# A change to a kernel

A Trainium2 kernel in raw Bass. Each change is traced through the code before it is run; then its result is given, and at the end why.

## The inputs

The reference program's inputs, by name, type and shape:

~~~text
L0_attn_x: float32 [1, 4096, 512]
L0_attn_w_qkv: float32 [1536, 512]
L0_attn_w_out: float32 [512, 512]
L0_attn_w_c1: float32 [128, 512]
L0_attn_w_c2: float32 [1, 128]
L0_ffn_w_gate: int8 [512, 2048]
L0_ffn_w_up: int8 [512, 2048]
L0_ffn_w_down: int8 [2048, 512]
L0_ffn_s_gate: float32 [2048]
L0_ffn_s_up: float32 [2048]
L0_ffn_s_down: float32 [512]
~~~

## The kernel

This version passes the check below. Parts that the changes do not touch are left out, as marked.

~~~python
from contextlib import ExitStack
import concourse.bass as bass
from concourse import mybir
F32 = mybir.dt.float32
F16 = mybir.dt.float16
BF16 = mybir.dt.bfloat16
I32 = mybir.dt.int32
ALU = mybir.AluOpType
ACT = mybir.ActivationFunctionType
AX = mybir.AxisListType
P = 128
EMB = 512
HEADS = 16
HEAD_DIM = EMB // HEADS
HALF = HEAD_DIM // 2
WINDOW = 64
# ... lines 17 to 19 left out
KC = EMB // P
TILE = 512
NB = TILE // P
HG = 4
NG = HEADS // HG
STEPS = NB * NG
X1_SCALE = 2.0 ** 10
PROB_BITS = 14
MASKED = -(2.0 ** 120)
EXPONENT_BITS = 0x7F800000
assert STEPS == INTER // P and WINDOW * 2 == P
def done(kind, instruction, steps=1):
    instruction.then_inc(kind[0], steps)
def wait(kind, eng, tile, n):
    sem, per_tile = kind
    value = tile * per_tile + (n + 1)
    if isinstance(value, int) and value <= 0:
        return
    eng.wait_ge(sem, value)
def free_view(ap, dims, offset=0):
    return bass.AP(ap.tensor, ap.offset + offset, [list(ap.ap[0])] + [list(d) for d in dims])
def build(nc, x, xT, w_qkvT, w_outT, w_gate, w_up, w_down, s_gate, s_up, s_down, rope, mask_mid, mask_first, unit,
# ... lines 42 to 47 left out
    with ctx:
        def sb(name, shape, dt):
            return ctx.enter_context(nc.sbuf_tensor(name, shape, dt))
        def sem(name):
            return ctx.enter_context(nc.semaphore(name))
# ... lines 53 to 78 left out
        qkT = sb("qkT", [P, 2 * NB + 1, HEADS, P], F16)
        v_own = sb("v_own", [P, NB, HEADS, 2, HEAD_DIM], F16)
        v_cross = sb("v_cross", [P, NB + 1, HEADS, 2, HEAD_DIM], F16)
        probs = sb("probs", [P, 2, HG, P], F32)
        row_sum = sb("row_sum", [P, 2, HG], F32)
# ... lines 84 to 86 left out
        inv_sum = sb("inv_sum", [P, 2, HG], F32)
# ... lines 88 to 97 left out
        x_rows = qkT[:, 0:2, :, :].rearrange("p s h c -> p (s h c)").bitcast(F32).rearrange("p (b n) -> p b n", b=NB)
# ... lines 99 to 101 left out
        split_flat = [fuse[:, :, :, :].rearrange("p s a t -> p (s a t)")[:, at * 2 * TILE:at * 2 * TILE + 2 * HEADS * P]
                      for at in SPLIT_AT]
        qk_split = [flat.rearrange("p (z h r d) -> p z h r d", z=2, h=HEADS, r=4) for flat in split_flat]
        x1_split = qkT[:, 2:4, :, :].rearrange("p s h c -> p (s h c)").rearrange("p (b z n) -> p b z n", b=NB, z=2)
        o_rows = v_own[:, :, :, :, :].rearrange("p b h z d -> p (b h z d)").bitcast(F32)\
            .rearrange("p (b n) -> p b n", b=NB)
        def halves(rows):
            return rows.bitcast(F16).rearrange("p (z h c) -> p z h c", z=2, h=HG)
        xT_slots = [halves(xT_sb[:, i, :, :].rearrange("p k t -> p (k t)")) for i in range(NB)]
        y_slots = [halves(y[:, i, :]) for i in range(2)]
        wu_slots = [wu[:, i, 0:2 * HG * P].rearrange("p (z h c) -> p z h c", z=2, h=HG) for i in range(2)]
# ... lines 113 to 120 left out
        S_BANKS, O_BANK = (4, 6, 5), 7
# ... lines 122 to 126 left out
        DOWN_BANKS = (5, 7)
        def ev(name, per_tile):
            return sem(name), per_tile
        v_done = ev("v_done", NB)
        qk_done = ev("qk_done", NB)
        scores_done = ev("scores_done", STEPS)
        pv_done = ev("pv_done", STEPS)
        gate_done = ev("gate_done", STEPS)
        up_done = ev("up_done", STEPS)
        down_done = ev("down_done", NB)
        proj_done = ev("proj_done", NB)
        v_high = ev("v_high", NB)
        qk_high = ev("qk_high", 4 * NB)
        fuse_high = ev("fuse_high", STEPS)
        exp_done = ev("exp_done", STEPS)
        probs_high = ev("probs_high", STEPS)
        tanh_done = ev("tanh_done", STEPS)
        x1_high = ev("x1_high", NB)
        k_carried = ev("k_carried", 1)
        tables_scaled = ev("tables_scaled", 1)
# ... lines 147 to 152 stand in the diff
        fused = ev("fused", STEPS)
        fuse_low = ev("fuse_low", STEPS)
        sum_inverted = ev("sum_inverted", STEPS)
        probs_ready = ev("probs_ready", STEPS)
        probs_low = ev("probs_low", STEPS)
        v_low = ev("v_low", NB)
        o_kept = ev("o_kept", STEPS // 2)
        down_read = ev("down_read", NB)
        ln2_chain = ev("ln2_chain", 4 * NB)
        y_ready = ev("y_ready", NB)
        proj_read = ev("proj_read", NB)
        ln1_chain = ev("ln1_chain", 3 * NB)
        x1_ready = ev("x1_ready", NB)
        x1_low = ev("x1_low", NB)
        x1_moved = ev("x1_moved", NB)
        rstd2 = ev("rstd2", NB)
        rstd1 = ev("rstd1", NB)
        xmax_found = ev("xmax_found", 1)
        xmax_spread = ev("xmax_spread", 1)
        scale_chain = ev("scale_chain", 8)
# ... lines 173 to 179 stand in the diff
        passed = sem("passed")
        tables_in = sem("tables_in")
        rows_in = sem("rows_in")
        first_rows_in = sem("first_rows_in")
        y_moved = [sem(f"y_moved{i}") for i in range(2)]
        wout_in, wffn_in, const_in, sdown_in = sem("wout_in"), sem("wffn_in"), sem("const_in"), sem("sdown_in")
        wq_even_in = [sem(f"wq_even_in{k}") for k in range(KC)]
        wq_odd_in, wv_in = sem("wq_odd_in"), sem("wv_in")
        setup = sem("setup")
        SETUP_MAXIMA = KC + 1 + NB + 2
        pool_setup = sem("pool_setup")
        v_setup = sem("v_setup")
        v_spread = sem("v_spread")
        V_SETUP_STEPS = 9
        next_xT_in = sem("next_xT_in")
        consts_ready = sem("consts_ready")
        sdown_scaled = sem("sdown_scaled")
        fuse_inverted = sem("fuse_inverted")
        raw_const = y[:, :, :].rearrange("p a n -> p (a n)")
# ... lines 199 to 208 stand in the diff
            wait(xT_in[j], eng, a, 15)
        def qk_banks(j, ffn):
            even, odd = (2 * (j % 2), 2 * (j % 2) + 1) if ffn else FIRST_QK_BANKS[j]
            return bank32[even], bank32[odd]
        def v_bank(j, ffn):
            return bank32[(V_BANKS if ffn else FIRST_V_BANKS)[j]]
        def proj_bank(j, ffn):
            return bank32[j if ffn else FIRST_PROJ_BANKS[j]]
        def s_bank(s, ffn):
            return bank32[S_BANKS[s % 3] if ffn or s >= 3 else FIRST_S_BANKS[s]]
        def split_place(s, ffn):
            return xT_slots[s % 2] if ffn else (y_slots + wu_slots)[s % 4]
        def probsT_place(s, ffn):
            return (xT_slots[2:] + y_slots)[s % 4] if ffn else x1_slots[s % NB]
        def wait_probsT(eng, a, s, ffn):
            if ffn:
                wait(probsT_in[s % 4], eng, a - 1, 16 * (s // 4 + 1) - 1)
            else:
                eng.wait_ge(first_probsT_in[s % NB], 16 * (s // NB + 1))
        def wait_v_cross(eng, a, j):
            wait(v_cross_in[j], eng, a, 31)
# ... lines 230 to 235 left out
        def low_operands(j, i, ffn):
            z, odd = i // 2, i % 2
            part = slice(odd * HALF, (odd + 1) * HALF)
            twice = slice(2, 4) if z == 0 else slice(1, 4, 2)
            exact = free_view(rope_place(j, ffn)[2 * odd], [[HALF, HEADS], [0, 2], [1, HALF]], z * EMB // 2)
            high = free_view(qk_split[j % 2][:, z, 0, 0, part], [[P, HEADS], [0, 2], [1, HALF]])
            return qk_split[j % 2][:, z, :, twice, part], exact, high
        def probs_place(s, ffn):
            if ffn or s % 4 < 2:
                return probs[:, s % 2, :, :]
            return ffn_tmp[:, s % 2, :].rearrange("p (h c) -> p h c", h=HG)
        def bodies(eng, first, body):
            first()
            with eng.Fori(1, NT - 1) as t:
# ... lines 250 to 254 left out
        def _(sp):
            def load_xT(a, j, ffn=True):
                wait(*((pv_done, sp, a - 1, STEPS - 1) if ffn else (v_done, sp, a - 1, j)))
                src = xT.rearrange("(k p) s -> p k s", p=P)[:, :, bass.ds(a * TILE + j * P, P)]
                sp.dma_start(xT_sb[:, j, :, :], src).then_inc(xT_in[j][0], 16)
            def load_tables(a):
                wait(rope_read, sp, a - 1, NB - 1)
                src = rope[bass.ds(a * TILE, TILE), :].rearrange("(b p) c -> p b c", p=P)
                sp.dma_start(tables[:, :, :, :].rearrange("p b c i -> p b (c i)"), src).then_inc(tables_in, 16)
            def turn_qk(a, j):
                if j == 2 and not (isinstance(a, int) and a == 0):
                    for half in range(2):
                        wait_x1T(sp, a - 1, half)
                        sp.sem_inc(passed, 1)
                if j < 2:
                    wait(x1_moved, sp, a - 1, 2 * j + 1)
                    sp.sem_inc(passed, 1)
                wait(qk_low, sp, a, j)
                sp.sem_inc(passed, 1)
# ... lines 274 to 287 stand in the diff
                    sp.dma_start(v_cross[part, b, :, :, :].rearrange("p h z d -> p (h z d)"),
                                 v_own[part, j, :, :, :].rearrange("p h z d -> p (h z d)")).then_inc(v_cross_in[j][0], 16)
            def load_rows(a, j):
                if j == 0:
                    wait(scores_done, sp, a, 2 * NG - 1)
                sp.dma_start(x_rows[:, j, :], x[bass.ds(a * TILE + j * P, P), :]).then_inc(rows_in, 16)
            def turn_probs(a, s, ffn):
                wait(pv_done, sp, a, s - 4)
                sp.sem_inc(passed, 1)
                if ffn and s in (2, 3):
                    sp.wait_ge(y_moved[s - 2], ((a - 1) * (NB // 2) + 1) * 16)
                    sp.sem_inc(passed, 1)
                wait(probs_low, sp, a, s)
                sp.sem_inc(passed, 1)
                sp.dma_start_transpose(probsT_place(s, ffn).rearrange("p z h c -> p (z h) c"),
                                       split_place(s, ffn).rearrange("p z h c -> p (z h c)"))\
                    .then_inc(probsT_in[s % 4][0] if ffn else first_probsT_in[s % NB], 16)
            def turn_x1(f, j):
                wait(x1_low, sp, f, j)
                sp.sem_inc(passed, 1)
                sp.dma_start_transpose(x1T[:, :, :, j * P:(j + 1) * P].rearrange("p z k t -> p (z k) t"),
                                       x1_split[:, j, :, :].rearrange("p z n -> p (z n)")).then_inc(x1T_in[j // 2][0], 16)
            w_src = w_qkvT.rearrange("(k p) n -> p k n", p=P)
            load_xT(0, 0)
            for k in range(KC):
                sp.dma_start(wqkv[:, k, 0:EMB], w_src[:, k, 0:EMB]).then_inc(wq_even_in[k], 16)
            load_xT(0, 1)
            sp.dma_start(wqkv[:, :, EMB:2 * EMB], w_src[:, :, EMB:2 * EMB]).then_inc(wq_odd_in, 16)
            for src, dst in ((s_gate, s_raw[:, 0:STEPS]), (s_up, s_raw[:, STEPS:2 * STEPS])):
                sp.dma_start(dst, src).then_inc(const_in, 16)
            for j in range(2, NB):
                load_xT(0, j)
            load_tables(0)
            sp.dma_start(wqkv[:, :, 2 * EMB:], w_src[:, :, 2 * EMB:]).then_inc(wv_in, 16)
            sp.dma_start(next_xT.rearrange("p (k s) -> p k s", k=KC),
                         xT.rearrange("(k p) s -> p k s", p=P)[:, :, TILE:2 * TILE]).then_inc(next_xT_in, 16)
            sp.dma_start(sdown[:, :], s_down.to_broadcast([P, EMB])).then_inc(sdown_in, 16)
            sp.dma_start(wout[:, :, :], w_outT.rearrange("(k p) n -> p k n", p=P)).then_inc(wout_in, 16)
# ... lines 326 to 355 stand in the diff
                        turn_probs(a, s, ffn)
                        if s < 2:
                            cross_v(a, NB - 2 + s)
                        if 0 <= s - (2 * NG - 2) < NB:
                            load_rows(a, s - (2 * NG - 2))
                    if more:
                        for j in range(NB):
                            load_xT(a + 1, j)
                        load_tables(a + 1)
            bodies(sp, first, body)
        @block.gpsimd
        def _(pool):
            pool.memset(half_power[:, :], -0.5).then_inc(pool_setup, 1)
            pool.wait_ge(setup, SETUP_MAXIMA)
            pool.partition_all_reduce(power[:, 0:2], largest[:, 0:2], P, bass.bass_isa.ReduceOp.absmax)\
                .then_inc(pool_setup, 1)
            pool.wait_ge(v_setup, 3)
            pool.partition_all_reduce(power[:, 2:5], largest[:, 2:5], P, bass.bass_isa.ReduceOp.absmax)\
                .then_inc(v_spread, 1)
            def split_probs(a, s, ffn):
                wait(probs_high, pool, a, s)
                place = split_place(s, ffn)
                done(probs_low, pool.tensor_tensor(place[:, 1, :, :], probs_place(s, ffn), place[:, 0, :, :],
                                                   ALU.subtract))
            def split_fuse(f, s):
                wait(fuse_high, pool, f, s)
                done(fuse_low, pool.tensor_tensor(fuse[:, s, 1, :], ffn_tmp[:, s % 2, :], fuse[:, s, 0, :],
                                                  ALU.subtract))
            def spread_maximum(a):
                wait(xmax_found, pool, a - 1, 0)
                pool.sem_inc(passed, 1)
                done(xmax_spread, pool.partition_all_reduce(power[:, 0:1], largest[:, 0:1], P,
                                                            bass.bass_isa.ReduceOp.absmax))
            def keep_x1(a, j, ffn):
# ... lines 390 to 400 stand in the diff
                pool.tensor_tensor(place[0], place[0], place[1], ALU.subtract)
                done(rope_done, pool.tensor_tensor(place[2], place[2], place[3], ALU.add))
            def invert_deviation1(a, j):
                i = j % 2
                wait(ln1_chain, pool, a, 3 * j + 2)
                done(rstd1, pool.tensor_tensor(rstd[:, i:i + 1], mean_var[:, i, 1:2], half_power[:, :], ALU.pow))
# ... lines 407 to 429 stand in the diff
                wait(x1_moved, pool, a, NB - 1)
                pool.sem_inc(passed, 1)
                wait(qk_low, pool, a, NB - 1)
                pool.dma_start(wd[:, :, :], w_down.rearrange("(s p) n -> p s n", p=P)).then_inc(wffn_in, 16)
# ... lines 434 to 440 stand in the diff
                        split_probs(a, s - 1, ffn)
                    if s:
                        split_fuse(f, s - 1)
                if attn:
                    split_probs(a, STEPS - 1, ffn)
                split_fuse(f, STEPS - 1)
                if attn:
                    for j in range(NB):
                        invert_deviation1(a, j)
                    if more:
                        spread_maximum(a)
                for j in range(NB):
                    i = 2 + j % 2
                    wait(ln2_chain, pool, f, 4 * j + 3)
# ... lines 455 to 460 stand in the diff
            def product(dst, pairs):
                for i, (lhsT, rhs) in enumerate(pairs):
                    last = pe.matmul(dst, lhsT, rhs, start=(i == 0), stop=(i == len(pairs) - 1))
                return last
            def qkv(j, part, dst, parts=range(KC)):
                cols = slice(part * EMB, (part + 1) * EMB)
                for k in parts:
                    last = pe.matmul(dst, xT_sb[:, j, k, :], wqkv[:, k, cols], start=(k == 0), stop=(k == KC - 1))
                return last
            def project_even(a, j, ffn, early=False, parts=range(KC)):
                wait_xT(pe, a, j)
                if parts[0]:
                    pass
                elif early:
                    wait(*((v_low, pe, a - 1, 2) if j == 0 else (proj_read, pe, a - 1, 0)))
                elif ffn:
# ... lines 477 to 479 left out
                even, _ = qk_banks(j, ffn)
                for k in parts:
# ... lines 482 to 484 left out
            def project_odd(a, j, ffn, early=False, parts=range(KC)):
                if parts[0] == 0 and early:
                    wait(*((v_low, pe, a - 1, 2) if j == 0 else (proj_read, pe, a - 1, 1)))
                if j == 0 and not ffn:
                    pe.wait_ge(wq_odd_in, 16)
                last = qkv(j, 1, qk_banks(j, ffn)[1], parts)
                if parts[-1] == KC - 1:
                    done(qk_done, last)
            def project_v(a, j, ffn, parts=range(KC)):
                if parts[0]:
# ... lines 495 to 506 left out
                last = qkv(j, 2, v_bank(j, ffn), parts)
                if parts[-1] == KC - 1:
                    done(v_done, last)
            def scores(a, s, ffn):
                b, g = s // NG, s % NG
                dst = s_bank(s, ffn)
                if not ffn:
                    if s == 0:
                        pe.wait_ge(consts_ready, 1)
                    elif s < 3:
                        wait(rope_read, pe, a, 1)
                    elif s in (4, 5):
                        wait(rope_read, pe, a, 2)
                    elif s >= 3:
                        wait(probs_ready, pe, a, s - 3)
                    mask = mask_start if s < NG else mask_tile
                    for quarter in range(4):
# ... lines 524 to 530 stand in the diff
                    wait(k_carried, pe, a, 0)
                if ffn and s >= 3:
                    wait(probs_ready, pe, a, s - 3)
                elif ffn:
                    wait(v_low, pe, a, s)
                for h in range(HG):
                    head = HG * g + h
                    k_block = qkT[:, 2 * NB - 1 - b, head, :]
                    k_first = free_view(k_block, [[HEADS * P + WINDOW, 2], [1, WINDOW]])
                    for quarter, keys in enumerate((k_first, k_first, k_block, k_block)):
                        rows = slice(quarter * P // 4, (quarter + 1) * P // 4)
                        last = pe.matmul(dst[rows, h * P:(h + 1) * P], qkT[:, b, head, rows], keys,
                                         start=ffn, stop=ffn or h == HG - 1)
                done(scores_done, last)
            def weigh_v(a, s, ffn):
                b, g = s // NG, s % NG
# ... lines 547 to 550 left out
                if s == 0:
                    wait(v_low, pe, a, NB - 1 if ffn else 0)
# ... lines 553 to 555 left out
                for half, v in ((0, v_cross), (1, v_own)):
                    for z in range(2):
                        for h in range(HG):
                            weights = free_view(probsT_place(s, ffn)[:, 0, h, half * WINDOW:(half + 1) * WINDOW],
                                                [[HG * P, 2], [1, WINDOW]])
                            last = pe.matmul(dst[h * HEAD_DIM:(h + 1) * HEAD_DIM, half * P:(half + 1) * P],
                                             v[:, b, HG * g + h, z, :], weights, start=(z == 0), stop=(z == 1))
                done(pv_done, last)
            def inner(w, s, dst, rows=slice(0, TILE)):
                cols = slice(s * P, (s + 1) * P)
                return product(dst[:, rows], [(w[:, k, cols], x1T[:, z, k, rows]) for k in range(KC) for z in range(2)])
            def project_o(a, j, ffn):
# ... lines 568 to 572 left out
                else:
                    wait(*((rope_read, pe, a, NB - 1), (v_low, pe, a, NB - 1), (probs_ready, pe, a, STEPS - 3),
                           (probs_ready, pe, a, STEPS - 2))[j])
                done(proj_done, product(proj_bank(j, ffn), [(o_rows[:, j, k * P:(k + 1) * P], wout[:, k, :]) for k in range(KC)]))
            def down(f, j, attn):
                if j >= 2:
                    wait(down_read, pe, f, j - 2)
                elif attn:
# ... lines 581 to 583 left out
                rows = slice(j * P, (j + 1) * P)
                for s in range(STEPS):
                    if j == 0 and (s == 0 or s >= STEPS - 2):
                        wait(fuse_low, pe, f, STEPS - 3 if s == 0 else s)
                    for z in range(2):
                        last = pe.matmul(bank32[DOWN_BANKS[j % 2]], fuse[:, s, z, rows], wd[:, s, :],
                                         start=(s == 0 and z == 0), stop=(s == STEPS - 1 and z == 1))
                done(down_done, last)
            def warm_up():
                wait(k_carried, pe, 0, 0)
                zeros = qkT[:, 2 * NB, 0:HG, WINDOW:P]
                for _ in range(8):
                    pe.matmul(bank32[7][0:WINDOW, 0:HG * WINDOW].rearrange("p (h c) -> p h c", h=HG),
                              qkT[:, 2 * NB, 0, WINDOW:P], zeros, start=True, stop=True)
# ... lines 598 to 638 left out
            def body(t, attn, ffn, more):
                a, f = t, t - 1
                if attn:
# ... lines 642 to 648 left out
                for s in range(STEPS):
                    gate_bank, up_bank = bank32[2 * (s % 2)], bank32[2 * (s % 2) + 1]
                    rows = slice(0, TILE)
                    if s == 0 and not attn:
                        wait(proj_read, pe, f, 1)
                        wait_x1T(pe, f, 0)
                        rows = slice(TILE // 2, TILE)
                        inner(wg, s, gate_bank, slice(0, TILE // 2))
                    if s == 0:
                        pe.wait_ge(wffn_in, 3 * 16)
                        for half in range(2):
                            wait_x1T(pe, f, half)
                    if s >= 2:
                        wait(gated, pe, f, s - 2)
                    elif attn:
# ... lines 664 to 670 left out
                    if attn:
# ... lines 672 to 680 left out
                if attn:
# ... lines 682 to 687 left out
                for j in range(NB):
                    down(f, j, attn)
                if more:
# ... lines 691 to 696 left out
        def _(act):
# ... lines 698 to 708 left out
            def split_high(a, j, ffn):
                wait(rope_done, act, a, j)
                if j >= 2:
                    wait_qkT(act, a, j - 2)
                for i in range(4):
                    z, odd = i // 2, i % 2
                    src = free_view(rope_place(j, ffn)[2 * odd], [[HALF, HEADS], [0, 2], [1, HALF]], z * EMB // 2)
                    twice = slice(0, 2) if z == 0 else slice(0, 4, 2)
                    done(qk_high, copy(qk_split[j % 2][:, z, :, twice, odd * HALF:(odd + 1) * HALF], src))
            def keep_v(a, j, ffn):
                if ffn:
                    wait(proj_done, act, a - 1, j)
                if j == 0 and ffn:
                    wait(scale_chain, act, a - 1, 7)
                    wait_v_cross(act, a - 1, NB - 1)
                    copy(v_cross[WINDOW:P, 0, :, :, :].rearrange("p h z d -> p (h z d)"),
                         v_cross[WINDOW:P, NB, :, :, :].rearrange("p h z d -> p (h z d)"), carry_scale[WINDOW:P, :])
# ... lines 726 to 728 left out
                done(v_high, copy(v_own[:, j, :, 0, :], v_bank(j, ffn).rearrange("p (h d) -> p h d", h=HEADS),
# ... lines 730 to 732 left out
            def exponentials(a, s, ffn):
                wait(bias_done, act, a, s)
                wait(sum_inverted, act, a, s - 2)
                for h in range(HG):
                    unit = s_bank(s, ffn)[:, h * P:(h + 1) * P]
                    last = act.activation(unit, unit, ACT.Exp,
                                          bias=neg_max[:, s % 2, h // 3, h % 3:h % 3 + 1], scale=qk_scale[:, 2:3],
                                          accum_out=row_sum[:, s % 2, h:h + 1])
                done(exp_done, last)
            def keep_probs_high(a, s, ffn):
                if s == 0 and ffn:
                    wait(v_done, act, a, NB - 1)
                buffers = 2 if ffn else 4
                if s >= buffers:
                    wait_probsT(act, a, s - buffers, ffn)
                wait(probs_ready, act, a, s)
                done(probs_high, copy(split_place(s, ffn)[:, 0, :, :], probs_place(s, ffn)))
            def split_x1_high(a, j, ffn):
                wait(x1_ready, act, a, j)
                done(x1_high, copy(x1_split[:, j, 0, :], rows_place(ffn)[:, j, :], X1_SCALE))
            def first():
                a, ffn = 0, False
                act.wait_ge(wv_in, 16)
                squares(largest[:, 3:4], wqkv[:, :, 2 * EMB:], x1[:, :, :])
                act.wait_ge(next_xT_in, 16)
                squares(largest[:, 4:5], next_xT, wg[:, 0:2, :].rearrange("p k n -> p (k n)").bitcast(F32))
# ... lines 759 to 774 stand in the diff
                for j in range(NB):
                    split_x1_high(a, j, ffn)
            def body(t, attn, ffn, more):
                a, f = t, t - 1
                if attn:
                    split_high(a, 1, ffn)
                    keep_v(a, 0, ffn)
                    split_high(a, 2, ffn)
                    keep_v(a, 1, ffn)
                    split_high(a, 3, ffn)
                    keep_v(a, 2, ffn)
                    exponentials(a, 0, ffn)
                    keep_v(a, 3, ffn)
                for s in range(STEPS):
                    if attn and s:
                        exponentials(a, s, ffn)
# ... lines 791 to 793 left out
                    if attn and s - 1 in SPLIT_AT:
                        wait_qkT(act, a, 2 + SPLIT_AT.index(s - 1))
                    if attn and s == 0:
                        keep_probs_high(a, s, ffn)
                    if attn and s == 1:
                        wait(qk_low, act, a, NB - 1)
                    if s:
                        keep_fuse_high(f, s - 1)
                if attn:
                    keep_probs_high(a, STEPS - 1, ffn)
                keep_fuse_high(f, STEPS - 1)
                if attn:
# ... lines 806 to 811 left out
                if more:
                    split_high(a + 1, 0, ffn)
            act.dma_start(raw_const[:, 0:P], mask_first).then_inc(y_moved[0], 16)
            act.dma_start(raw_const[:, P:2 * P], mask_mid).then_inc(y_moved[1], 16)
            act.dma_start(raw_const[:, 2 * P:3 * P], unit).then_inc(const_in, 16)
            act.wait_ge(consts_ready, 1)
            copy(warm[:, :], tanh_scale[:, 0:1])
            bodies(act, first, body)
            for i in range(2):
                act.wait_ge(y_moved[i], 16 * (1 + NT * NB // 2))
        @block.vector
        def _(dve):
            def rope_products(a, j, ffn, parts=range(4)):
                even, odd = qk_banks(j, ffn)
                heads = [[HALF, 2 * HEADS], [1, HALF]]
                def table(i):
                    return free_view(tables[:, j, i, :], [[0, 2 * HEADS], [1, HALF]])
                if parts[0] == 0:
# ... lines 830 to 836 stand in the diff
                    src = (even, odd, odd, even)[i]
                    last = dve.tensor_tensor(free_view(place[i], heads), free_view(src, heads), table(i), ALU.mult)
                if parts[-1] == 3:
                    done(rope_read, last)
            def rope_sums(a, j, ffn):
                place = rope_place(j, ffn)
# ... lines 843 to 859 stand in the diff
                wait(sum_inverted, dve, a, s)
                inverse = free_view(inv_sum[:, s % 2, :], [[1, HG], [0, P]])
                wait(probs_low, dve, a, s - 2 if ffn else s - 4)
                units = s_bank(s, ffn).rearrange("p (h c) -> p h c", h=HG)
                done(probs_ready, dve.scalar_tensor_tensor(out=probs_place(s, ffn), in0=units, scalar=2.0 ** PROB_BITS,
                                                            in1=inverse, op0=ALU.mult, op1=ALU.mult))
            def keep_o(a, pair):
                wait(pv_done, dve, a, 2 * pair + 1)
                b, g = pair // 2, 2 * (pair % 2)
                parts = bank32[O_BANK].rearrange("p (q z c) -> p q c z", q=4, z=2)
                done(o_kept, dve.tensor_reduce(o_rows[:, b, g * P:(g + 2) * P].rearrange("p (q c) -> p q c", q=4),
                                               parts, AX.X, ALU.add))
            def maxima(a, s, ffn):
                wait(scores_done, dve, a, s)
                if not ffn:
                    done(max_done, dve.tensor_reduce(row_max[:, s % 2, 0:2, 0:2],
# ... lines 876 to 879 left out
                for h in range(HG):
                    unit = s_bank(s, ffn)[:, h * P:(h + 1) * P]
                    last = dve.tensor_tensor_reduce(out=unit, in0=unit, in1=mask_tile[:, :], scale=1.0, scalar=MASKED,
                                                    op0=ALU.add, op1=ALU.max, accum_out=row_max[:, s % 2, h // 2, h % 2:h % 2 + 1])
                done(max_done, last)
# ... lines 885 to 920 left out
            def finish_x1(a, j, ffn):
                wait(rstd1, dve, a, j)
                rows = rows_place(ffn)[:, j, :]
                done(x1_ready, dve.tensor_scalar(rows, rows, mean_var[:, j % 2, 0:1],
                                                  rstd[:, j % 2:j % 2 + 1], ALU.subtract, ALU.mult))
            def split_x1(a, j, ffn):
                wait(x1_high, dve, a, j)
                done(x1_low, dve.scalar_tensor_tensor(out=x1_split[:, j, 1, :], in0=rows_place(ffn)[:, j, :], scalar=X1_SCALE,
                                                       in1=x1_split[:, j, 0, :], op0=ALU.mult, op1=ALU.subtract))
# ... lines 930 to 940 left out
            def finish_y(f, j):
                rows_y, i = y[:, j % 2, :], 2 + j % 2
                wait(rstd2, dve, f, j)
                done(y_ready, dve.tensor_scalar(rows_y, rows_y, mean_var[:, i, 0:1], rstd[:, i:i + 1],
                                                 ALU.subtract, ALU.mult))
# ... lines 946 to 976 left out
            def attention_step(a, s, ffn):
                if ffn and s >= 4 and s % 2 == 0:
                    keep_o(a, s // 2 - 2)
# ... lines 980 to 984 left out
                    bias(a, s + 1)
                if not early and (s or not ffn):
                    weights(a, s, ffn)
            before = qkT[:, 2 * NB, :, WINDOW:P]
            def carry_keys(a):
                wait(scale_chain, dve, a - 1, 7)
                wait_qkT(dve, a - 1, NB - 1)
                done(k_carried, dve.tensor_scalar(before, qkT[:, NB, :, WINDOW:P], carry_scale[:, :], None, ALU.mult))
            def first_rope(a):
                start_tables(a)
                rope_products(a, 0, True)
                rope_sums(a, 0, True)
            def first():
                a, ffn = 0, False
                start_tables(a)
# ... lines 1000 to 1037 stand in the diff
                dve.wait_ge(v_setup, V_SETUP_STEPS + 1)
                take_x1(a, 2, ffn)
                start_x1(a, 2, ffn)
                keep_o(a, STEPS // 2 - 1)
                split_x1(a, 0, ffn)
                split_x1(a, 1, ffn)
                finish_x1(a, 2, ffn)
                take_x1(a, 3, ffn)
                start_x1(a, 3, ffn)
                split_x1(a, 2, ffn)
                finish_x1(a, 3, ffn)
                split_x1(a, 3, ffn)
                dve.tensor_scalar(power[:, 2:3].bitcast(I32), power[:, 2:3].bitcast(I32), EXPONENT_BITS, None, ALU.bitwise_and)\
                    .then_inc(fuse_inverted, 1)
                dve.wait_ge(fuse_inverted, 1)
                dve.reciprocal(fuse_inv[:, :], power[:, 2:3]).then_inc(fuse_inverted, 1)
# ... lines 1054 to 1059 left out
            def body(t, attn, ffn, more):
                a, f = t, t - 1
                if attn:
                    for j in range(NB):
                        if j:
                            rope_products(a, j, ffn)
# ... lines 1066 to 1073 left out
                for s in range(STEPS):
                    if s:
                        swiglu(f, s - 1)
                    if attn:
                        attention_step(a, s, ffn)
                swiglu(f, STEPS - 1)
                if attn:
                    keep_o(a, STEPS // 2 - 2)
                    for j in range(NB + 2):
# ... lines 1083 to 1085 left out
                        if j == 1:
                            keep_o(a, STEPS // 2 - 1)
# ... lines 1088 to 1091 left out
                    if more:
                        tile_maximum(a)
                start_y(f, 0)
                if more:
# ... lines 1096 to 1100 left out
                if more:
# ... lines 1102 to 1128 left out
            dve.memset(v_cross[WINDOW:P, 0, :, :, :].rearrange("p h z d -> p (h z d)"), 0.0)
# ... lines 1130 to 1173 left out
def kernel(L0_attn_x, L0_attn_w_qkv, L0_attn_w_out, L0_attn_w_c1, L0_attn_w_c2, L0_ffn_w_gate, L0_ffn_w_up,
# ... lines 1175 to 1190 left out
    row, key = np.arange(WINDOW)[:, None], np.arange(WINDOW)[None, :]
    own = np.where(key <= row, 0.0, MASKED)
    earlier = np.where(key > row, 0.0, MASKED)
    nothing = np.full((WINDOW, WINDOW), MASKED)
# ... lines 1195 to 1219 left out
~~~

## The check

Each version is built for the chip and then run in the instruction-level simulator with its race detector on. The run must end, and the outputs must be finite and agree with the reference within bounds. A version can fail by a data race, a semaphore race, a deadlock, NaN or inf, wrong values, a read of memory that it has not written, or a refusal by the build. The simulator fills memory that was never written with NaN and refuses most reads of bytes that still belong to an earlier tile.

## Change 1, to the kernel above

~~~diff
--- before.py
+++ after.py
@@ -147,6 +147,7 @@
         rope_read = ev("rope_read", NB)
         rope_done = ev("rope_done", NB)
         qk_low = ev("qk_low", NB)
+        first_qk_low = sem("first_qk_low")
         max_done = ev("max_done", STEPS)
         bias_done = ev("bias_done", STEPS)
         gated = ev("gated", STEPS)
@@ -173,7 +174,7 @@
         qkT_in = [ev(f"qkT_in{j}", 32) for j in range(NB)]
         probsT_in = [ev(f"probsT_in{i}", 16 * STEPS // 4) for i in range(4)]
         first_probsT_in = [sem(f"first_probsT_in{i}") for i in range(NB)]
-        first_qkT_in = [[sem(f"first_qkT_in{j}_{g}") for g in range(NG)] for j in range(NB)]
+        first_qkT_in = [[sem(f"first_qkT_in{j}_{g}") for g in range(2)] for j in range(NB)]
         v_cross_in = [ev(f"v_cross_in{j}", 32) for j in range(NB)]
         x1T_in = [ev(f"x1T_in{i}", 32) for i in range(2)]
         xT_in = [ev(f"xT_in{j}", 16) for j in range(NB)]
@@ -199,10 +200,15 @@
         s_raw = ffn_tmp[:, 0, 0:2 * STEPS]
         def wait_qkT(eng, a, j):
             if isinstance(a, int) and a == 0:
-                for g in range(NG):
-                    eng.wait_ge(first_qkT_in[j][g], 32)
+                for half in range(2):
+                    eng.wait_ge(first_qkT_in[j][half], 32)
             else:
                 wait(qkT_in[j], eng, a - 1, 31)
+        def wait_qk_low(eng, a, j):
+            if isinstance(a, int) and a == 0 and j < 2:
+                eng.wait_ge(first_qk_low, j + 1)
+            else:
+                wait(qk_low, eng, a, j)
         def wait_x1T(eng, f, half):
             wait(x1T_in[half], eng, f, 31)
         def wait_xT(eng, a, j):
@@ -274,14 +280,15 @@
                 for z, slot in ((0, j), (1, 2 * NB - 1 - j)):
                     sp.dma_start_transpose(qkT[:, slot, :, :], split_flat[j % 2][:, z * HEADS * P:(z + 1) * HEADS * P])\
                         .then_inc(qkT_in[j][0], 16)
-            def first_turn_qk(j, g):
-                if g == 0:
-                    wait(qk_low, sp, 0, j)
+            def first_turn_qk(j, half):
+                if half == 0:
+                    wait_qk_low(sp, 0, j)
                     sp.sem_inc(passed, 1)
+                heads = slice(half * HEADS // 2, (half + 1) * HEADS // 2)
                 for z, slot in ((0, j), (1, 2 * NB - 1 - j)):
-                    at = (z * HEADS + g * HG) * P
-                    sp.dma_start_transpose(qkT[:, slot, g * HG:(g + 1) * HG, :], split_flat[j % 2][:, at:at + HG * P])\
-                        .then_inc(first_qkT_in[j][g], 16)
+                    at = (z * HEADS + heads.start) * P
+                    sp.dma_start_transpose(qkT[:, slot, heads, :], split_flat[j % 2][:, at:at + HEADS * P // 2])\
+                        .then_inc(first_qkT_in[j][half], 16)
             def cross_v(a, j):
                 wait(v_low, sp, a, j)
                 for part, b in ((slice(0, WINDOW), j), (slice(WINDOW, P), j + 1)):
@@ -326,30 +333,32 @@
             sp.dma_start(first_x_rows, x[0:TILE, :].rearrange("(b p) n -> p b n", p=P)).then_inc(first_rows_in, 16)
             def first():
                 a = 0
-                for j in range(2):
-                    for g in range(NG):
-                        first_turn_qk(j, g)
-                cross_v(a, 0)
+                first_turn_qk(0, 0)
+                first_turn_qk(0, 1)
+                first_turn_qk(1, 0)
                 for s in range(STEPS):
                     turn_probs(a, s, False)
-                    if s in (1, 2, 7, 8):
-                        j, g = {1: (2, 0), 2: (2, 2), 7: (3, 0), 8: (3, 2)}[s]
-                        first_turn_qk(j, g)
-                        first_turn_qk(j, g + 1)
-                    if s in (4, 6, 8):
-                        cross_v(a, s // 2 - 1)
-                    if s in (6, 9):
+                    if s == 0:
+                        first_turn_qk(1, 1)
+                    if s in (2, 3):
+                        first_turn_qk(2, s - 2)
+                    if s in (4, 7):
                         for j in range(2):
-                            load_xT(a + 1, 2 * (s // 9) + j, False)
-                    if s == 7:
+                            load_xT(a + 1, 2 * (s // 7) + j, False)
+                    if s in (5, 6):
+                        first_turn_qk(3, s - 5)
+                    if s == 8:
                         load_tables(a + 1)
             def body(t, attn, ffn, more):
                 a, f = t, t - 1
+                if attn:
+                    turn_qk(a, 0)
                 for j in range(NB):
                     turn_x1(f, j)
                 if attn:
                     for j in range(NB):
-                        turn_qk(a, j)
+                        if j:
+                            turn_qk(a, j)
                         if 1 <= j < NB - 1:
                             cross_v(a, j - 1)
                     for s in range(STEPS):
@@ -390,11 +399,12 @@
                 wait(x1_ready, pool, a, j)
                 pool.sem_inc(passed, 1)
                 done(x1_moved, pool.tensor_copy(x1[:, j, :], rows_place(ffn)[:, j, :]))
-            def split_low(a, j, ffn):
-                for i in range(4):
+            def split_low(a, j, ffn, parts=range(4)):
+                for i in parts:
                     wait(qk_high, pool, a, 4 * j + i)
                     last = pool.tensor_tensor(*low_operands(j, i, ffn), ALU.subtract)
-                done(qk_low, last)
+                if parts[-1] == 3:
+                    done(qk_low, last, 1 if ffn or j > 2 else 3)
             def rope_sums(a, j, ffn):
                 place = rope_place(j, ffn)
                 wait(rope_read, pool, a, j)
@@ -407,23 +417,25 @@
             def first():
                 a, ffn = 0, False
                 rope_sums(a, 2, ffn)
+                split_low(a, 2, ffn)
                 for s in range(STEPS):
                     split_probs(a, s, ffn)
-                    if s == 0:
-                        split_low(a, 2, ffn)
-                    if s == 3:
+                    if s == 2:
                         rope_sums(a, 3, ffn)
-                    if s == 4:
-                        split_low(a, 3, ffn)
+                    if s in (3, 4):
+                        split_low(a, 3, ffn, range(2 * (s - 3), 2 * (s - 2)))
                 for j in range(2):
                     invert_deviation1(a, j)
                 for i in range(NB):
                     pool.wait_ge(first_probsT_in[i], 16 * STEPS // NB)
                 for src, dst in ((w_gate, wg), (w_up, wu)):
                     pool.dma_start(dst[:, :, :], src.rearrange("(k p) n -> p k n", p=P)).then_inc(wffn_in, 16)
+                split_low(a + 1, 0, True)
+                for j in range(2):
+                    keep_x1(a, j, ffn)
                 for j in range(2, NB):
                     invert_deviation1(a, j)
-                for j in range(NB):
+                for j in range(2, NB):
                     keep_x1(a, j, ffn)
                 wait(x1_low, pool, a, NB - 1)
                 pool.sem_inc(passed, 1)
@@ -434,7 +446,7 @@
             def body(t, attn, ffn, more):
                 a, f = t, t - 1
                 if attn:
-                    for j in range(NB):
+                    for j in range(1, NB):
                         split_low(a, j, ffn)
                 for s in range(STEPS):
                     if attn and s:
@@ -455,6 +467,8 @@
                     done(rstd2, pool.tensor_tensor(rstd[:, i:i + 1], mean_var[:, i, 1:2], half_power[:, :], ALU.pow))
                     if attn:
                         keep_x1(a, j, ffn)
+                if more:
+                    split_low(a + 1, 0, ffn)
             bodies(pool, first, body)
         @block.tensor
         def _(pe):
@@ -524,7 +538,7 @@
                         rows = slice(quarter * P // 4, (quarter + 1) * P // 4)
                         pe.matmul(dst[rows, :].rearrange("p (h c) -> p h c", h=HG), unit_rows[:, rows],
                                   free_view(mask[:, :], [[0, HG], [1, P]]), start=True, stop=False)
-                    pe.wait_ge(first_qkT_in[b][g], 32)
+                    pe.wait_ge(first_qkT_in[b][g // 2], 32)
                 elif g == 0:
                     wait_qkT(pe, a, b)
                 if s == 0:
@@ -759,16 +773,16 @@
                 split_high(a, 0, ffn)
                 split_high(a, 1, ffn)
                 exponentials(a, 0, ffn)
+                split_high(a, 2, ffn)
                 exponentials(a, 1, ffn)
                 keep_v(a, 0, ffn)
                 keep_probs_high(a, 0, ffn)
-                split_high(a, 2, ffn)
                 for s in range(2, STEPS):
                     exponentials(a, s, ffn)
                     keep_probs_high(a, s - 1, ffn)
                     if s in (5, 7, 9):
                         keep_v(a, s // 2 - 1, ffn)
-                    if s == 6:
+                    if s == 5:
                         split_high(a, 3, ffn)
                 keep_probs_high(a, STEPS - 1, ffn)
                 split_high(a + 1, 0, True)
@@ -830,7 +844,7 @@
                     wait(qk_done, dve, a, j)
                 if j >= 2:
                     wait(qk_high, dve, a, 4 * (j - 2) + 3)
-                    wait(qk_low, dve, a, j - 2)
+                    wait_qk_low(dve, a, j - 2)
                 place = rope_place(j, ffn)
                 for part in parts:
                     i = (0, 3, 1, 2)[part]
@@ -843,17 +857,22 @@
                 wait(rope_read, dve, a, j)
                 dve.tensor_tensor(place[0], place[0], place[1], ALU.subtract)
                 done(rope_done, dve.tensor_tensor(place[2], place[2], place[3], ALU.add))
-            def split_low(a, j, ffn):
+            def first_split_low(j):
                 for i in range(4):
-                    wait(qk_high, dve, a, 4 * j + i)
-                    last = dve.tensor_tensor(*low_operands(j, i, ffn), ALU.subtract)
-                done(qk_low, last)
+                    wait(qk_high, dve, 0, 4 * j + i)
+                    last = dve.tensor_tensor(*low_operands(j, i, False), ALU.subtract)
+                last.then_inc(first_qk_low, 1)
             def split_v(a, j, ffn):
                 wait(v_high, dve, a, j)
                 done(v_low, dve.scalar_tensor_tensor(out=v_own[:, j, :, 1, :],
                                                       in0=v_bank(j, ffn).rearrange("p (h d) -> p h d", h=HEADS),
                                                       scalar=v_scale[:, 1:2], in1=v_own[:, j, :, 0, :],
                                                       op0=ALU.mult, op1=ALU.subtract))
+            def cross_v(a, j):
+                wait(v_low, dve, a, j)
+                for part, b in ((slice(0, WINDOW), j), (slice(WINDOW, P), j + 1)):
+                    done(v_cross_in[j], dve.tensor_copy(v_cross[part, b, :, :, :].rearrange("p h z d -> p (h z d)"),
+                                                        v_own[part, j, :, :, :].rearrange("p h z d -> p (h z d)")), 16)
             def weights(a, s, ffn):
                 wait(exp_done, dve, a, s)
                 done(sum_inverted, dve.reciprocal(inv_sum[:, s % 2, :], row_sum[:, s % 2, :]))
@@ -1000,38 +1019,40 @@
                 rope_products(a, 0, ffn)
                 rope_sums(a, 0, ffn)
                 rope_products(a, 1, ffn, range(2))
-                split_low(a, 0, ffn)
+                first_split_low(0)
                 rope_products(a, 1, ffn, range(2, 4))
                 rope_sums(a, 1, ffn)
+                rope_products(a, 2, ffn)
                 maxima(a, 0, ffn)
                 bias(a, 0)
                 first_v_scale()
                 maxima(a, 1, ffn)
                 bias(a, 1)
-                rope_products(a, 2, ffn)
-                split_low(a, 1, ffn)
+                first_split_low(1)
                 weights(a, 0, ffn)
                 maxima(a, 2, ffn)
                 bias(a, 2)
                 weights(a, 1, ffn)
                 split_v(a, 0, ffn)
+                cross_v(a, 0)
                 for s in range(2, STEPS):
                     attention_step(a, s, ffn)
                     if s >= 5 and s % 2:
                         keep_o(a, (s - 5) // 2)
                     if s in (5, 7, 9):
                         split_v(a, s // 2 - 1, ffn)
-                    if s == 4:
+                        cross_v(a, s // 2 - 1)
+                    if s == 3:
                         rope_products(a, 3, ffn)
                     if s in (11, 14):
                         take_x1(a, s // 14, ffn)
                 next_scales(a, ffn)
                 for j in range(2):
                     start_x1(a, j, ffn)
-                keep_o(a, STEPS // 2 - 2)
                 carry_keys(a + 1)
                 start_tables(a + 1)
                 rope_products(a + 1, 0, True)
+                keep_o(a, STEPS // 2 - 2)
                 for j in range(2):
                     finish_x1(a, j, ffn)
                 rope_sums(a + 1, 0, True)
~~~

### Trace

1. The diff, hunk by hunk.
- New semaphore `first_qk_low`.
- `first_qkT_in` shrinks from NG=4 to 2 per block. `wait_qkT` waits on two halves, and a new `wait_qk_low` handles tile 0, j<2.
- `first_turn_qk` moves 8 heads per transpose.
- SP `first`: new order, no `cross_v`, `load_xT` at s=4 and 7, tables at s=8.
- SP `body`: `turn_qk(a, 0)` goes before `turn_x1`.
- Pool `split_low`: parts, and increments of 3 or 1.
- Pool `first`: `split_low` 2 and 3 move, `split_low(1,0)` is new, and `keep_x1(0..1)` is earlier.
- Pool `body`: j=0 moves to the end of the previous trip.
- PE waits on `g // 2`.
- ACT: `split_high` 2 and 3 are earlier.
- DVE: `first_split_low`, `cross_v` as copies, `rope_products` 2 and 3 earlier, `keep_o(6)` after `rope_products(1,0)`.

2. `qk_low` counts. In tile 0 Pool gives 3 at j=2 (`1 if ffn or j > 2 else 3`) and 1 at j=3, total 4. `wait(qk_low, ., 0, 2)` asks 3 and j=3 asks 4. `split_low(1,0,True)` adds 1, giving 5, and `wait(qk_low, sp, 1, 0)` asks 4+1=5. Body t adds three for j=1..3 (to 8), then one for the next tile (9 = 2*4+1). With `more` false nothing extra is added. Only Pool increments it now, and only DVE increments `first_qk_low` (1, then 2). The counts agree.

3. `first_qkT_in`. Each half gets two transposes of 16, so 32. For half 1, z=1: `at` = (16+8)*128 = 3072, plus 1024 = 4096, the end of the flat split. The destination is heads 8..15. PE step g=2 waits half 1 and uses heads 8..11. `k_first` also reads slot 2*NB-b, the previous block's keys with the same heads, already waited for by PE. All these transposes come from SP, so there is one transpose stream.

4. Start of `first`, could it hang? DVE now does `rope_products(0,2)` before `maxima(0)`. Its waits are `qk_done(2)`, `qk_high(3)` and `first_qk_low` 1. PE's order is left out, but the old DVE ran this before `weights(0)`, and `scores(3)` waits `probs_ready(0)`, so project 2 precedes `scores(3)`. `scores(1)` and `scores(2)` wait only `rope_read(1)`, already given. ACT does `exponentials(0)`, then `split_high(2)`, which needs Pool's `rope_sums(2)` and both halves of block 0. SP issues those first. Pool's `split_low(2)` follows, then `split_probs(0)`. SP's `first_turn_qk(1,0)` needs `first_qk_low` 2, given by DVE before `weights(0)` without needing SP's later work. No cycle is visible.

5. Block 3. Pool blocks after `split_probs(2)` on `rope_read(3)`, given by DVE after `attention_step(3)`. `weights(3)` has no positive `probs_low` wait. Pool then blocks after `split_probs(3)` on `qk_high` 12 and 13, given by ACT at s=5 after `exponentials(5)`, `keep_probs_high(4)` and `keep_v(1)`. `weights(4)` needs `probs_low(0)` and `weights(5)` needs `probs_low(1)`, both given. `keep_v(1)` needs PE's v block 1, which must precede `weigh_v(4)` because that step reads it. `scores(5)` also precedes `weigh_v(4)`, since `v_low(1)` comes after DVE's step 5. The remaining unknown is whether PE issues project 3 before `scores(7)`; those lines are left out.

6. SP at s=4 and s=7. `load_xT(1,2)` and `(1,3)` wait `v_done` 2 and 3 before `turn_probs(8)`. Old code demanded `v_low(0,3)` before `turn_probs(9)`. `keep_o(2)` at DVE s=9 expects only `pv_done(5)`, so PV trails by about four steps and v block 3 should be issued before `weigh_v(8)`. That is likely, not shown. The table load waits `rope_read(0,3)`, done at s=3.

7. `cross_v` on DVE. Each copy keeps its partitions (0..63 or 64..127), from f16 SBUF to f16 SBUF, legal. It waits `v_low(a,j)`, the completion of the same-engine producer. Two increments of 16 make 32, as `wait_v_cross` asks. Could tile 1's DMA increments meet tile 0's wait? SP's copy waits `v_low(1,j)`, behind ACT's `wait(proj_done, act, a - 1, j)` in `keep_v`, itself after PE's use. `keep_o` overwrites `v_own` later on DVE, after a `pv_done` wait.

8. Early `keep_x1(0)` and `(1)` write `x1[:, 0]` and `x1[:, 1]`, which in tile 0 are taken to hold the transposed probabilities of steps 12 and 13 (`x1_slots[s % NB]`). Formerly `invert_deviation1(3)` came first, behind `keep_o(7)`. Now `finish_x1(0)` and `(1)` on DVE come after `keep_o(a, 6)`, which waits `pv_done(13)`. `x1_ready` therefore carries the PE reads of both slots. Rows 2 and 3 still come after `invert_deviation1(3)`. The split at two is exactly covered.

9. SP body: `turn_qk(a,0)` writes slots 0 and 7. Slot 0 holds `x_rows` 0 and 1, read also by ACT and DVE when splitting x1. The SP waits on `x1_low` now come later. But `qk_low(a,0)` needs `qk_high(a,0)`, and that needs `rope_done(a,0)`. DVE's `first_rope` stands in an `if more` part after the x1 loop. ACT's `split_high(a + 1, 0, ffn)` ends its body. The x1 reads precede both on their in-order engines, as far as the printed frame shows. `x1_split` is in slots 2 and 3, untouched here.

10. Does that earlier turn deadlock against x1T? `qk_low(a,0)` needs PE's project of tile a block 0, done at the end of the previous trip, before gate work on x1T. In `first`, DVE does `rope_products(1,0)` before any `split_x1`, and ACT does `split_high(1,0)` before `split_x1_high`. There is no dependence on x1T.

11. Pool's low parts at body end write `qk_split[0]`, inside `fuse`, which `down` reads. They follow ACT's high parts through `qk_high`. ACT itself follows `rope_done`, from `qk_done(a+1,0)`. PE's closing lines are left out, but ACT's write to the same region at this point is unchanged, so the new write starts strictly later. SP cannot transpose before `qk_low`. Pool gives all `rstd2` first, so DVE's `finish_y` is not held.

12. `keep_o(6)` after `rope_products(1,0)`. If `weigh_v(14)` waits `o_kept(6)` and PE issues project (1,0) after it, DVE waits on `qk_done` for ever. The `early` form waits only `v_low(a-1, 2)`, given at s=7, which points to issue in the middle of the loop, before `weigh_v(14)`. xT block 0 is loaded from s=4. The deciding PE lines are left out.

13. Weighing: no fault appears in the printed lines. The riskiest new access is `keep_x1(0..1)` over the probability slots, closed by `keep_o`'s `wait(pv_done, dve, a, 2 * pair + 1)` with pair 6 ahead of `finish_x1`. The residual risk is a hang through PE's hidden order (steps 5, 6, 12). The forecast is a pass.

Verdict before the run: it passes the check (chance of passing: 77 in 100).

### Result

The version passed the check. It also gave the right result on a Trainium2 chip.

## Why change 1 passed

A near version failed with a semaphore race:

~~~text
SemaphoreRace: SP (I-76) waits for semaphore $119 qk_low >= 2, which can be met by DVE (I-5624) (incremented it to 2) and also by Pool (I-617) (incremented it to 3): on hardware the wait may pass after either.
~~~

From that version to this one:

~~~diff
--- before.py
+++ after.py
@@ -148,4 +148,5 @@
         rope_done = ev("rope_done", NB)
         qk_low = ev("qk_low", NB)
+        first_qk_low = sem("first_qk_low")
         max_done = ev("max_done", STEPS)
         bias_done = ev("bias_done", STEPS)
@@ -204,4 +205,9 @@
             else:
                 wait(qkT_in[j], eng, a - 1, 31)
+        def wait_qk_low(eng, a, j):
+            if isinstance(a, int) and a == 0 and j < 2:
+                eng.wait_ge(first_qk_low, j + 1)
+            else:
+                wait(qk_low, eng, a, j)
         def wait_x1T(eng, f, half):
             wait(x1T_in[half], eng, f, 31)
@@ -277,5 +283,5 @@
             def first_turn_qk(j, half):
                 if half == 0:
-                    wait(qk_low, sp, 0, j)
+                    wait_qk_low(sp, 0, j)
                     sp.sem_inc(passed, 1)
                 heads = slice(half * HEADS // 2, (half + 1) * HEADS // 2)
@@ -399,5 +405,5 @@
                     last = pool.tensor_tensor(*low_operands(j, i, ffn), ALU.subtract)
                 if parts[-1] == 3:
-                    done(qk_low, last)
+                    done(qk_low, last, 1 if ffn or j > 2 else 3)
             def rope_sums(a, j, ffn):
                 place = rope_place(j, ffn)
@@ -839,5 +845,5 @@
                 if j >= 2:
                     wait(qk_high, dve, a, 4 * (j - 2) + 3)
-                    wait(qk_low, dve, a, j - 2)
+                    wait_qk_low(dve, a, j - 2)
                 place = rope_place(j, ffn)
                 for part in parts:
@@ -852,9 +858,9 @@
                 dve.tensor_tensor(place[0], place[0], place[1], ALU.subtract)
                 done(rope_done, dve.tensor_tensor(place[2], place[2], place[3], ALU.add))
-            def split_low(a, j, ffn):
+            def first_split_low(j):
                 for i in range(4):
-                    wait(qk_high, dve, a, 4 * j + i)
-                    last = dve.tensor_tensor(*low_operands(j, i, ffn), ALU.subtract)
-                done(qk_low, last)
+                    wait(qk_high, dve, 0, 4 * j + i)
+                    last = dve.tensor_tensor(*low_operands(j, i, False), ALU.subtract)
+                last.then_inc(first_qk_low, 1)
             def split_v(a, j, ffn):
                 wait(v_high, dve, a, j)
@@ -1014,5 +1020,5 @@
                 rope_sums(a, 0, ffn)
                 rope_products(a, 1, ffn, range(2))
-                split_low(a, 0, ffn)
+                first_split_low(0)
                 rope_products(a, 1, ffn, range(2, 4))
                 rope_sums(a, 1, ffn)
@@ -1023,5 +1029,5 @@
                 maxima(a, 1, ffn)
                 bias(a, 1)
-                split_low(a, 1, ffn)
+                first_split_low(1)
                 weights(a, 0, ffn)
                 maxima(a, 2, ffn)
~~~

The easiest thing to break was the tile 0 count of finished low parts. Two engines produce them: DVE for blocks 0 and 1, Pool for blocks 2 and 3. Change 1 moves `rope_products(a, 2, ffn)`, which already stood before DVE's second low split, up to before `maxima(a, 0, ffn)`. It also lets Pool run `split_low(a, 2, ffn)` before `split_probs`.

The near version counted both engines on `qk_low`. DVE's block 0 plus Pool's block 2 could therefore make 2 while block 1 was unfinished. The message names this: SP's `qk_low >= 2` can be met by DVE (I-5624) or by Pool (I-617). The rule behind the message is that an increment which a wait does not count, and which could meet the wait in place of a counted one, must be ordered after the wait or after the increments that the wait counts; Pool's block 2 was ordered after neither. On hardware SP could then transpose block 1's split early.

Before change 1, Pool's block 2 came after `split_probs(a, 0, ffn)`. That needs `probs_ready` from DVE's `weights(a, 0, ffn)`, which stood after `split_low(a, 1, ffn)`.

Here `last.then_inc(first_qk_low, 1)` gives DVE its own semaphore, and `wait_qk_low` reads it for tile 0, j < 2. `done(qk_low, last, 1 if ffn or j > 2 else 3)` adds 3 once, so waits for 3, 4 and 5 keep their values and all increments come from Pool in its order.

The trace in hindsight. The forecast was right. Step 2 decided it: "Only Pool increments it now, and only DVE increments `first_qk_low`". It recounted the totals correctly, but never stated the hazard that the split removes, and step 13 ranked `keep_x1` as the riskiest place instead.

Step 4 is false where it says `scores(1)` and `scores(2)` "wait only `rope_read(1)`". Both also run `pe.wait_ge(first_qkT_in[b][g // 2], 32)`, on half 0 and half 1 of block 0. Those transposes follow `first_qk_low` 1, so no cycle results.

Steps 5, 6, 9, 10, 11 and 12 leaned on left-out lines or a guessed PE order. The order in step 9, x1 reads before the next tile's rope sums and high parts, does not hold in `first`, where `rope_sums(a + 1, 0, True)` and `split_high(a + 1, 0, True)` precede the x1 splits; the place of tile 0's rows, `rows_place`, is left out. The result settles the hang doubts of steps 5, 6 and 12: the run ended, in the simulator and on the chip.

To carry over. When work is reordered so that two engines increment one counting semaphore, check for each wait value whether the other engine's increment can arrive first. A correct final total does not show that it cannot.
